# A change to a kernel

A Trainium2 kernel in Tile for eight cores. Each change is traced through the code before it is run; then its result is given, and at the end why.

## The inputs

From the reference program:

~~~python
kernel_name = 'mk_xattn_seq_d1_seqx_r4_088bf2'
~~~

The reference program's inputs, by name, type and shape, before any split over the cores:

~~~text
x: bfloat16 [8, 112, 320]
ctx_2048: bfloat16 [8, 375, 512]
fside_S_0: bfloat16 [112]
L0_xattn_W_q: bfloat16 [320, 320]
L0_xattn_W_k: bfloat16 [512, 320]
L0_xattn_W_v: bfloat16 [512, 320]
L0_xattn_W_k_ip: bfloat16 [512, 320]
L0_xattn_W_v_ip: bfloat16 [512, 320]
L0_xattn_W_out: bfloat16 [320, 320]
L0_xattn_b_out: bfloat16 [320]
~~~

## The kernel

This version passes the check below.

~~~python
import numpy as np
import ml_dtypes
from concourse import mybir
from concourse.libnrt import PhysicalAddress, get_dma_mask_from_physical, logical_to_physical_core_id
BF = mybir.dt.bfloat16
F32 = mybir.dt.float32
ACT = mybir.ActivationFunctionType
ALU = mybir.AluOpType
AX = mybir.AxisListType
ET = mybir.EngineType
S, C, T, E = 112, 320, 375, 512
H, DH, NT = 20, 16, 4
TX = T - NT
TP = 384
TCH = [(0, 128), (128, 128), (256, 115)]
TROW = [128, 128, 119]
COFF = [0, 128, 192]
CORES = ("core_a", "core_b", "hbm")
BANK = 2048
W4 = 4 * S
QP = W4 + 16
OP = 8 * S + 16
OCH = [(0, 0), (64, 64), (192, 0)]
G1H = 8
LO, HI = 1e-15, 1e15
IPLIM = 40.0
GC = 3 * H + H * NT
GOOD = int(np.float32(GC * S).view(np.int32))
def input_shard_spec():
    return {"x": (CORES, None, None), "ctx_2048": (CORES, None, None)}
def _consts():
    m = np.zeros((128, 10), np.float32)
    p = np.arange(128)
    m[:, 0] = 0.25 * ((p // 16) % 2 == 0)
    m[:, 1] = 0.25 * ((p // 16) % 2 == 1)
    m[p, 2 + p // 16] = 1.0
    return m
def kernel(tc, ins, outs):
    nc = tc.nc
    x, ctx, fs = ins["x"], ins["ctx_2048"], ins["fside_S_0"]
    wq, wk, wv = ins["L0_xattn_W_q"], ins["L0_xattn_W_k"], ins["L0_xattn_W_v"]
    wki, wvi, wo, bo = (ins["L0_xattn_W_k_ip"], ins["L0_xattn_W_v_ip"],
                        ins["L0_xattn_W_out"], ins["L0_xattn_b_out"])
    out = outs[0]
    cst_d = nc.inline_tensor(_consts().astype(ml_dtypes.bfloat16), name="cst")
    V, A, P, M = nc.vector, nc.scalar, nc.gpsimd, nc.tensor
    with tc.sbuf_pool(name="sb", bufs=1) as sb, tc.psum_pool(name="ps", bufs=1) as ps:
        def st(shape, dt, name):
            return sb.tile(shape, dt, name=name)
        cnt = [0]
        def pt(bank, shape, dt=F32):
            cnt[0] += 1
            return ps.tile(shape, dt, name=f"ps{cnt[0]}", tag=f"ps{cnt[0]}", offset=bank * BANK)
        cst = st([128, 10], BF, "cst_s")
        hm = st([128, 2], F32, "hm")
        ident = st([128, 128], BF, "ident")
        cx = st([128, 3, E], BF, "cx")
        xs = st([S, C], BF, "xs")
        wqs = st([128, 3, TP], BF, "wqs")
        wos = st([128, 3, C], BF, "wos")
        wks = st([128, 4, TP], BF, "wks")
        wvs = st([128, 4, C], BF, "wvs")
        wkis = st([128, 4, C], BF, "wkis")
        wvis = st([128, 4, C], BF, "wvis")
        fss = st([S, 1], BF, "fss")
        bos = st([1, C], BF, "bos")
        warm = st([128, 512], BF, "warm")
        tiny = st([128, 1], F32, "tiny")
        textT = st([128, 4, TP], BF, "textT")
        xT = st([128, 3, S], BF, "xT")
        qB = st([128, 2, 3, S], BF, "qB")
        kT = st([128, 3, TP], BF, "kT")
        G = st([128, 3, T], BF, "G")
        VA = st([128, 3, H, DH + 1 + NT], BF, "VA")
        ones = st([128, 128], BF, "ones")
        eall = st([128, 3, 3, OP], BF, "eall")
        pall = st([128, 5, 3, QP], BF, "pall")
        kB = st([128, 3, 32], BF, "kB")
        vB = st([128, 3, 80], BF, "vB")
        ipn = st([128, NT], F32, "ipn")
        ipr = st([128, NT], F32, "ipr")
        ipp = st([128, 2, 3, NT], F32, "ipp")
        gw = [st([128, T - i * 128], BF, f"gw{i}") for i in range(2)]
        gm = st([S, GC], BF, "gm")
        cl = st([S, H, 4], F32, "cl")
        bad = st([1, 1], F32, "bad")
        cnts = st([1, GC], F32, "cnts")
        en = [st([S, T], BF, f"en{i}") for i in range(2)]
        mx = st([S, H], F32, "mx")
        ipsq = st([128, 4, NT], BF, "ipsq")
        cm = st([128, H], F32, "cm")
        ipa = st([S, H, NT], F32, "ipa")
        vw = [st([128, C], BF, f"vw{g}") for g in range(2)]
        txt = st([S, H, DH], BF, "txt")
        pip = [st([S, 128], BF, f"pip{g}") for g in range(2)]
        fsf = st([S, 1], F32, "fsf")
        txtT = st([128, 3, S], BF, "txtT")
        pipT = [st([128, S], BF, f"pipT{g}") for g in range(2)]
        mine = st([S, C], BF, "mine")
        r4 = lambda w: w[:, :].rearrange("(c p) f -> p c f", p=128)
        for i, q in ((0, nc.sync), (1, nc.scalar), (2, nc.sync)):
            n = TROW[i]
            q.dma_start(out=cx[0:n, i, :], in_=ctx[0, i * 128:i * 128 + n, :])
        nc.scalar.dma_start(out=wks[:, :, 0:C], in_=r4(wk))
        nc.sync.dma_start(out=xs[:], in_=x[0])
        nc.sync.dma_start(out=cst[:], in_=cst_d[:, :])
        nc.sync.dma_start(out=wqs[:, 0:2, 0:C], in_=wq[0:256, :].rearrange("(c p) f -> p c f", p=128))
        nc.sync.dma_start(out=wqs[64:128, 2, 0:C], in_=wq[256:320, :])
        nc.sync.dma_start(out=wvs[:], in_=r4(wv))
        nc.sync.dma_start(out=wkis[:], in_=r4(wki))
        nc.sync.dma_start(out=wvis[:], in_=r4(wvi))
        nc.sync.dma_start(out=wos[:, 0, :], in_=wo[0:128, :])
        nc.sync.dma_start(out=wos[64:128, 1, :], in_=wo[128:192, :])
        nc.sync.dma_start(out=wos[:, 2, :], in_=wo[192:320, :])
        nc.sync.dma_start(out=fss[:], in_=fs[:].unsqueeze(1))
        nc.sync.dma_start(out=bos[:], in_=bo[:].unsqueeze(0))
        V.memset(warm[:], 0.0)
        V.memset(tiny[:], 1.0)
        P.memset(ident[:], 1.0)
        P.affine_select(ident[:], ident[:], pattern=[[-1, 128]], compare_op=ALU.is_equal, fill=0.0,
                        base=0, channel_multiplier=1)
        P.memset(textT[:, :, T:TP], 0.0)
        for i in range(2):
            P.memset(gw[i][:, 0:128], 1.0)
            P.memset(gw[i][:, 128:TX - i * 128], 2.0)
            P.memset(gw[i][:, TX - i * 128:], 1.0)
        P.memset(wqs[0:64, 2, :], 0.0)
        P.memset(ones[:], 1.0)
        P.memset(cm[:], -0.5)
        P.tensor_copy(hm[:], cst[:, 0:2])
        P.tensor_copy(wqs[:, :, C:], wqs[:, :, 256:C])
        P.tensor_copy(wks[:, :, C:], wks[:, :, 256:C])
        P.memset(VA[:, :, :, DH:DH + 1], 1.0)
        P.memset(eall[:, 0:2, :, 8 * S:], 0.0)
        P.memset(eall[:, 2, :, W4:W4 + 16], 0.0)
        P.memset(vB[:], 0.0)
        P.memset(pall[:, :, :, W4:], 0.0)
        P.memset(wos[0:64, 1, :], 0.0)
        P.memset(pip[0][:], 0.0)
        P.memset(pip[1][:], 0.0)
        P.memset(vw[0][:], 0.0)
        P.memset(vw[1][:], 0.0)
        with tc.manual_schedule(engines={ET.PE, ET.Activation, ET.DVE}):
            A.preload_act_table_set("natural_log_exp_and_others")
            A.activation(tiny[:], tiny[:], ACT.Exp)
            wp = pt(7, [128, 512])
            for _ in range(5):
                M.matmul(wp[:], lhsT=warm[:, 0:128], rhs=warm[:], start=True, stop=True)
            for i in range(3):
                n = TROW[i]
                p = pt(i, [128, 4, 128], BF)
                for c in range(4):
                    M.transpose(p[:, c, 0:n], cx[0:n, i, c * 128:(c + 1) * 128], ident[0:n, 0:n])
                (A.copy if i == 1 else V.tensor_copy)(textT[:, :, i * 128:i * 128 + n], p[:, :, 0:n])
            M.matmul(wp[:], lhsT=warm[:, 0:128], rhs=warm[:], start=True, stop=True)
            def cols(w, c, j):
                return w[:, c, 128 * j:128 * j + 128]
            def kt(j, b):
                p = pt(b, [128, TP])
                for c in range(4):
                    M.matmul(p[:], lhsT=cols(wks, c, j), rhs=textT[:, c, :], start=c == 0, stop=c == 3)
                (V.tensor_copy if j else A.copy)(kT[:, j, :], p[:])
            def gram(i, b):
                o, n = TCH[i]
                p = pt(b, [128, T - o])
                for c in range(4):
                    M.matmul(p[0:n, :], lhsT=textT[:, c, o:o + n], rhs=textT[:, c, o:T], start=c == 0, stop=c == 3)
                if i < 2:
                    V.tensor_tensor(G[0:n, i, o:], p[0:n, :], gw[i][0:n, :], ALU.mult)
                else:
                    V.tensor_copy(G[0:n, i, o:], p[0:n, :])
            def ipnorm():
                n2p = pt(2, [128, NT])
                for c in range(4):
                    M.matmul(n2p[:], lhsT=ones[:], rhs=ipsq[:, c, :], start=c == 0, stop=c == 3)
                V.tensor_scalar(ipn[:], n2p[:], 1e-24, 4.0, ALU.max, ALU.mult)
                P.tensor_tensor(ipr[:], ipn[:], cm[:, 0:NT], ALU.pow)
            def rnd(o, i):
                tt = [0, 0, 1, 1] if (o, i) == (2, 0) else [i] * 4
                p = pt(0, [128, 4, 512])
                rr = range(2, 4) if (o, i) == (2, 2) else range(4)
                for r in rr:
                    M.matmul(p[:, r, 0:2 * S].rearrange("p (e s) -> p e s", e=2),
                             lhsT=kT[32 * r:32 * r + 32, o, tt[r] * 128:tt[r] * 128 + 128],
                             rhs=qB[32 * r:32 * r + 32, :, o, :], start=True, stop=True)
                n = TCH[i][1]
                if o < 2:
                    d = eall[0:n, o, i, 0:8 * S].rearrange("p (r f) -> p r f", r=4)
                elif i == 0:
                    d = eall[0:n, o, 0:2, 0:W4].rearrange("p i (r f) -> p i r f", r=2)
                else:
                    d = eall[0:n, o, i, 0:W4].rearrange("p (r f) -> p r f", r=2)
                v = p[0:n, rr[0]:, 0:2 * S]
                A.activation(d, v.rearrange("p (i r) f -> p i r f", i=2) if (o, i) == (2, 0) else v, ACT.Exp)
            def vproj(i, b):
                o, n = TCH[i]
                p = pt(b, [128, C])
                for c in range(4):
                    M.matmul(p[0:n, :], lhsT=textT[:, c, o:o + n], rhs=wvs[:, c, :], start=c == 0, stop=c == 3)
                V.tensor_copy(VA[0:n, i, :, 0:DH], p[0:n, :].rearrange("p (h d) -> p h d", h=H))
                P.tensor_tensor(VA[0:n, i, :, DH + 1:], G[0:n, i, TX:].unsqueeze(1).broadcast_to([n, H, NT]),
                                ipr[0:n, :].unsqueeze(1).broadcast_to([n, H, NT]), ALU.mult)
            def eT(q, i, n):
                b = (q % 2) * W4
                return eall[0:n, q // 2, i, b:b + W4]
            def y(q, jj):
                oj, nj = TCH[jj]
                p = pt(4 + jj, [128, W4])
                for i in range(jj + 1):
                    n = TCH[i][1]
                    M.matmul(p[0:nj, :], lhsT=G[0:n, i, oj:oj + nj], rhs=eT(q, i, n), start=i == 0, stop=i == jj)
                V.tensor_tensor(pall[0:nj, q, jj, 0:W4], eT(q, jj, nj), p[0:nj, :], ALU.mult)
            def av(q, a, a0):
                for h in range(4):
                    b = (q % 2) * W4 + h * S
                    for i in range(3):
                        n = TCH[i][1]
                        M.matmul(a[:, a0 + h, 0:21], lhsT=eall[0:n, q // 2, i, b:b + 128], rhs=VA[0:n, i, 4 * q + h, :], start=i == 0, stop=i == 2)
            def nn(q, a, a0, ii=(0, 1, 2)):
                for h in range(4):
                    for i in ii:
                        n = TCH[i][1]
                        M.matmul(a[:, a0 + h, 21:22], lhsT=pall[0:n, q, i, h * S:h * S + 128], rhs=ones[0:n, 0:1], start=i == 0, stop=i == 2)
            def ipproj():
                p = pt(7, [128, 2, 3, NT])
                for g, w in ((0, wkis), (1, wvis)):
                    for j in range(3):
                        o = OCH[j][0] if g else COFF[j]
                        for c in range(4):
                            M.matmul(p[:, g, j, :], lhsT=w[:, c, o:o + 128], rhs=textT[:, c, TX:T], start=c == 0, stop=c == 3)
                V.tensor_copy(ipp[:], p[:])
                for j in range(3):
                    for g in range(2):
                        lo = OCH[j][1] if g else 0
                        nh = (128 - lo) // 16
                        c0 = 4 * (OCH[j][0] + lo) // 16
                        d = vB[lo:128, j, c0:c0 + nh * NT] if g else kB[:, j, :]
                        h0 = 2 + lo // 16
                        P.tensor_tensor(
                            d.rearrange("p (h m) -> p h m", m=NT),
                            ipp[lo:128, g, j, :].unsqueeze(1).broadcast_to([128 - lo, nh, NT]),
                            cst[lo:128, h0:h0 + nh].unsqueeze(2).broadcast_to([128 - lo, nh, NT]), ALU.mult)
            def ipscore():
                p = pt(7, [S, H * NT])
                for j in range(3):
                    k0 = 16 if j == 2 else 0
                    for e in range(2):
                        M.matmul(p[:, 32 * j:32 * j + 32 - k0], lhsT=qB[:, e, j, :], rhs=kB[:, j, k0:], start=e == 0, stop=e == 1)
                V.tensor_copy(ipa[:].rearrange("p h m -> p (h m)"), p[:])
                V.tensor_scalar(cl[:], ipa[:], -IPLIM, IPLIM, ALU.max, ALU.min)
                V.tensor_tensor(gm[:, 3 * H:].rearrange("p (h m) -> p h m", m=NT), cl[:], ipa[:], ALU.is_equal)
            def vwmm(g, b):
                h0, nh = (0, G1H) if g == 0 else (G1H, H - G1H)
                p = pt(b, [128, C])
                for j in range(3):
                    M.matmul(p[0:nh * NT, :], lhsT=vB[:, j, h0 * NT:(h0 + nh) * NT], rhs=wos[:, j, :], start=j == 0, stop=j == 2)
                A.copy(vw[g][0:nh * NT, :], p[0:nh * NT, :])
            class Grp:
                def __init__(self, g, h0, nh, a, tag=""):
                    self.g, self.h0, self.nh, self.a = g, h0, nh, a
                    t = lambda name, shape: st(shape, F32, f"{name}{g}{tag}")
                    self.D, self.D2, self.L, self.y, self.dn = (t(k, [S, nh]) for k in ("D", "D2", "L", "y", "dn"))
                    self.cl = t("cl", [S, nh, 2])
                    self.sm = t("sm", [S, nh, NT])
                def bc(self, v):
                    return v.unsqueeze(2).broadcast_to([S, self.nh, NT])
                def dd(self):
                    V.tensor_copy(self.D[:], self.a[0:S, :, DH])
                def rd(self):
                    V.reciprocal(self.dn[:], self.D[:])
                    V.scalar_tensor_tensor(self.D2[:], self.D[:], 1e-24, self.D[:], ALU.mult, ALU.mult)
                def text(self):
                    V.tensor_tensor(txt[:, self.h0:self.h0 + self.nh, :], self.a[0:S, :, 0:DH],
                                    self.dn[:].unsqueeze(2).broadcast_to([S, self.nh, DH]), ALU.mult)
                def rsq(self, h0, nh):
                    A.activation(self.L[:, h0:h0 + nh], self.a[0:S, h0:h0 + nh, 21], ACT.Ln)
                    A.activation(self.y[:, h0:h0 + nh], self.L[:, h0:h0 + nh], ACT.Exp, scale=-0.5)
                def good(self):
                    v = self.a[0:S, :, DH:22:21 - DH]
                    g = gm[:, 3 * self.h0:3 * (self.h0 + self.nh)].rearrange("p (h k) -> p h k", k=3)
                    V.tensor_scalar(self.cl[:], v, LO, HI, ALU.max, ALU.min)
                    V.tensor_tensor(g[:, :, 0:2], self.cl[:], v, ALU.is_equal)
                    V.tensor_tensor(g[:, :, 2], self.cl[:, :, 1], self.D2[:], ALU.is_ge)
                def sem(self):
                    V.tensor_tensor(self.sm[:], self.a[0:S, :, 17:21], self.bc(self.y[:]), ALU.mult)
                def add(self):
                    V.tensor_tensor(self.sm[:], self.sm[:], ipa[:, self.h0:self.h0 + self.nh, :], ALU.add)
                    A.activation(self.sm[:], self.sm[:], ACT.Exp)
                def tot(self):
                    V.tensor_reduce(self.dn[:], self.sm[:], AX.X, ALU.add)
                def inv(self):
                    V.reciprocal(self.dn[:], self.dn[:])
                def prob(self):
                    V.scalar_tensor_tensor(pip[self.g][:, 0:self.nh * NT].rearrange("p (h m) -> p h m", m=NT),
                                           self.sm[:], fsf[:, 0:1], self.bc(self.dn[:]), ALU.mult, ALU.mult)
                def safe_y(self):
                    V.tensor_copy(self.D[:], self.a[0:S, :, DH])
                    V.reciprocal(self.dn[:], self.D[:])
                    V.tensor_tensor(self.L[:], self.a[0:S, :, 21], self.dn[:], ALU.mult)
                    V.tensor_tensor(self.L[:], self.L[:], self.dn[:], ALU.mult)
                    V.tensor_scalar(self.L[:], self.L[:], 1e-24, None, ALU.max)
                    P.tensor_tensor(self.y[:], self.L[:], cm[0:S, 0:self.nh], ALU.pow)
                    V.tensor_tensor(self.y[:], self.y[:], self.dn[:], ALU.mult)
                def safe_add(self):
                    V.tensor_tensor(self.sm[:], self.sm[:], ipa[:, self.h0:self.h0 + self.nh, :], ALU.add)
                    V.tensor_reduce(self.D2[:], self.sm[:], AX.X, ALU.max)
                    V.tensor_tensor(self.sm[:], self.sm[:], self.bc(self.D2[:]), ALU.subtract)
                    A.activation(self.sm[:], self.sm[:], ACT.Exp)
            tf = txt[:].rearrange("p h d -> p (h d)")
            def res(po):
                for k in range(2):
                    f = slice(160 * k, 160 * k + 160)
                    M.matmul(po[k][:], lhsT=ident[0:S, 0:S], rhs=xs[:, f], start=True, stop=False)
                    M.matmul(po[k][:], lhsT=ones[0:1, 0:S], rhs=bos[:, f], start=False, stop=False)
            def acc(po, l, r, stop=False):
                for k in range(2):
                    M.matmul(po[k][:], lhsT=l, rhs=r[:, 160 * k:160 * k + 160], start=False, stop=stop)
            def outT(b, src, dst, eng):
                p = pt(b, [128, len(src), S], BF)
                for j, t in enumerate(src):
                    M.transpose(p[:, j, :], t, ident[0:S, 0:S])
                for j, t in enumerate(dst):
                    eng(t, p[:, j, :])
            V.tensor_tensor(ipsq[:], textT[:, :, TX:T], textT[:, :, TX:T], ALU.mult)
            kt(0, 4)
            p = pt(3, [128, 3, S], BF)
            for j in range(3):
                M.transpose(p[:, j, :], xs[:, COFF[j]:COFF[j] + 128], ident[0:S, 0:S])
            V.tensor_copy(xT[:], p[:])
            gram(2, 5)
            ipnorm()
            q0 = pt(7, [128, S])
            q1 = pt(6, [128, 2, S])
            for j in range(3):
                for k in range(3):
                    M.matmul(q1[:, j - 1, :] if j else q0[:], lhsT=cols(wqs, k, j), rhs=xT[:, k, :],
                             start=k == 0, stop=k == 2)
            for e in range(2):
                V.tensor_scalar(qB[:, e, 0, :], q0[:], hm[:, e:e + 1], None, ALU.mult)
            for e in range(2):
                A.activation(qB[:, e, 1:3, :], q1[:], ACT.Copy, scale=hm[:, e:e + 1])
            gram(0, 4)
            rnd(0, 0)
            gram(1, 7)
            kt(1, 5)
            rnd(0, 1)
            vproj(0, 4)
            kt(2, 6)
            rnd(0, 2)
            vproj(1, 7)
            vproj(2, 5)
            rnd(1, 0)
            y(0, 0), y(0, 2)
            rnd(1, 1)
            ipproj()
            y(0, 1)
            rnd(1, 2)
            y(1, 0), y(1, 2)
            ipscore()
            rnd(2, 0)
            y(1, 1)
            a1 = pt(7, [128, G1H, 22])
            av(0, a1, 0)
            nn(0, a1, 0)
            rnd(2, 2)
            y(2, 0), y(2, 1)
            av(1, a1, 4)
            nn(1, a1, 4)
            g1 = Grp(0, 0, G1H, a1)
            g1.rsq(0, G1H)
            a2 = pt(0, [128, H - G1H, 22])
            g2 = Grp(1, G1H, H - G1H, a2)
            y(2, 2)
            g1.dd()
            g1.rd()
            av(2, a2, 0)
            y(3, 0), y(3, 1)
            nn(2, a2, 0)
            g1.text()
            g1.sem()
            g1.add()
            y(3, 2)
            av(3, a2, 4)
            av(4, a2, 8)
            y(4, 0)
            nn(3, a2, 4)
            g1.tot()
            g1.inv()
            y(4, 1)
            g2.rsq(0, 8)
            g2.dd()
            y(4, 2)
            vwmm(0, 1)
            vwmm(1, 2)
            nn(4, a2, 8)
            V.tensor_copy(fsf[:], fss[:])
            g1.prob()
            g2.rsq(8, 4)
            g2.rd()
            g2.sem()
            g2.text()
            g2.add()
            g2.good()
            g1.good()
            txtp = lambda: outT(4, [tf[:, 0:128], pip[0][:]], [txtT[:, 0, :], pipT[0][:]], A.copy)
            txtq = lambda: outT(5, [tf[:, 64:192], tf[:, 192:320]], [txtT[:, 1, :], txtT[:, 2, :]], A.copy)
            txtp()
            txtq()
            fp = pt(6, [1, GC])
            M.matmul(fp[:], lhsT=ones[0:S, 0:1], rhs=gm[:], start=True, stop=True)
            A.activation(cnts[:], fp[:], ACT.Copy, accum_out=bad[:])
            g2.tot()
            g2.inv()
            g2.prob()
            good = nc.values_load(bad[:].bitcast(mybir.dt.int32), engines=(ET.PE, ET.Activation, ET.DVE, ET.Pool))
            with tc.If(good < GOOD):
                k = 0
                for o in range(3):
                    for r in range(2 if o == 2 else 0, 4):
                        for e in range(2):
                            h = 16 + 2 * (r - 2) + e if o == 2 else 8 * o + 2 * r + e
                            x0 = (2 * (r - 2) + e if o == 2 else 2 * r + e) * S
                            k += 1
                            p = pt(1 + k % 2, [S, T])
                            M.matmul(p[:], lhsT=qB[32 * r:32 * r + 32, e, o, :], rhs=kT[32 * r:32 * r + 32, o, 0:T],
                                     start=True, stop=True)
                            V.tensor_reduce(mx[:, h:h + 1], p[:, 0:TX], AX.X, ALU.max)
                            V.tensor_scalar(mx[:, h:h + 1], mx[:, h:h + 1], -1.0, None, ALU.mult)
                            A.activation(en[k % 2][:], p[:], ACT.Exp, bias=mx[:, h:h + 1])
                            pT = pt(3, [128, 3, S], BF)
                            for i in range(3):
                                c, n = TCH[i]
                                M.transpose(pT[0:n, i, :], en[k % 2][:, c:c + n], ident[0:S, 0:S])
                                V.tensor_copy(eall[0:n, o, i, x0:x0 + S], pT[0:n, i, :])
                b1, b2 = pt(7, [128, G1H, 22]), pt(0, [128, H - G1H, 22])
                s1, s2 = Grp(0, 0, G1H, b1, "s"), Grp(1, G1H, H - G1H, b2, "s")
                for q in range(5):
                    for jj in range(3):
                        y(q, jj)
                    av(q, b2 if q > 1 else b1, 4 * q - (G1H if q > 1 else 0))
                    nn(q, b2 if q > 1 else b1, 4 * q - (G1H if q > 1 else 0))
                for g in (s1, s2):
                    g.safe_y()
                    g.text()
                    g.sem()
                    g.safe_add()
                    g.tot()
                    g.inv()
                    g.prob()
                txtp()
                txtq()
            po = [pt(k, [S, 160]) for k in (1, 3)]
            res(po)
            for j in range(3):
                acc(po, txtT[:, j, :], wos[:, j, :])
            acc(po, pipT[0][:], vw[0][:])
            outT(7, [pip[1][:]], [pipT[1][:]], V.tensor_copy)
            acc(po, pipT[1][:], vw[1][:], stop=True)
            A.copy(mine[:, 0:160], po[0][:])
            V.tensor_copy(mine[:, 160:320], po[1][:])
        every = st([S, 7, C], BF, "every")
        P.memset(every[:], 0.0)
        nc.scalar.dma_start(out=out[0], in_=mine[:])
        with tc.collective(replica_groups=[list(range(8))], shared_outs=[every[:]], sems=1) as cc:
            (recv,) = cc.sems
            for arm in tc.SwitchCoreId([ET.Pool]):
                me, node = arm.logical % 8, arm.node_id_4
                phys = [logical_to_physical_core_id(arm.logical - me + r, node) for r in range(8)]
                mask = [get_dma_mask_from_physical(f, phys[0]) for f in phys]
                if me:
                    root = PhysicalAddress.from_phys(phys[0], node_id=node)
                    cc.remote_dma(every[:, me - 1, :], mine[:], remote_sem=recv, pid=root.pnc, routing_id=root.rid,
                                  dma_engine_mask=mask[me])
                else:
                    cc.wait_entry_barrier(synchronizes=[every[:]])
                    cc.wait_inc(recv, sum(m.bit_count() for m in mask[1:]), acquire=[every[:]])
        nc.sync.dma_start(out=out[1:8].rearrange("b s c -> s b c"), in_=every[:])
~~~

## The check

Each version is built for the chip and then run in the instruction-level simulator with its race detector on. The run must end, and the outputs must be finite and agree with the reference within bounds. A version can fail by a data race, a semaphore race, a deadlock, NaN or inf, wrong values, a read of memory that it has not written, or a refusal by the build. The simulator fills memory that was never written with NaN and refuses most reads of bytes that still belong to an earlier tile. Tile gives a tile its slot at its first write; tiles of one tag take their slots in the order in which the code first writes them, while other ready work may be reordered; a deadlock over slots is found when the kernel is built. The race detector takes semaphore waits and drains, with what follows from them, as order. Queue order serves between TensorE's matmuls and transposes, except in the row-tile case below; on another engine it does not order a compute instruction's write after an earlier compute instruction's read, whatever the distance. It also counts as data races, when nothing orders them, two engines on one PSUM bank and 32-partition quadrant, reads included; two matmuls from different row tiles of one tiling mode into one bank and quadrant; and two Pool instructions in which different Q7 cores both read or both write the same 16 partitions, the cores being counted from each operand's start partition. A wait on an engine's compute instruction covers its earlier compute instructions. Most reads of SBUF or PSUM bytes last written under another tensor's name are refused, padding included.

## Change 1, to the kernel above

~~~diff
--- before.py
+++ after.py
@@ -97,6 +97,7 @@
         txtT = st([128, 3, S], BF, "txtT")
         pipT = [st([128, S], BF, f"pipT{g}") for g in range(2)]
         mine = st([S, C], BF, "mine")
+        safe = st([S, C], BF, "safe")
         r4 = lambda w: w[:, :].rearrange("(c p) f -> p c f", p=128)
         for i, q in ((0, nc.sync), (1, nc.scalar), (2, nc.sync)):
             n = TROW[i]
@@ -412,6 +413,17 @@
             g2.tot()
             g2.inv()
             g2.prob()
+            po = [pt(k, [S, 160]) for k in (1, 3)]
+            def proj():
+                res(po)
+                for j in range(3):
+                    acc(po, txtT[:, j, :], wos[:, j, :])
+                acc(po, pipT[0][:], vw[0][:])
+                outT(7, [pip[1][:]], [pipT[1][:]], V.tensor_copy)
+                acc(po, pipT[1][:], vw[1][:], stop=True)
+            proj()
+            A.copy(mine[:, 0:160], po[0][:])
+            V.tensor_copy(mine[:, 160:320], po[1][:])
             good = nc.values_load(bad[:].bitcast(mybir.dt.int32), engines=(ET.PE, ET.Activation, ET.DVE, ET.Pool))
             with tc.If(good < GOOD):
                 k = 0
@@ -449,18 +461,13 @@
                     g.prob()
                 txtp()
                 txtq()
-            po = [pt(k, [S, 160]) for k in (1, 3)]
-            res(po)
-            for j in range(3):
-                acc(po, txtT[:, j, :], wos[:, j, :])
-            acc(po, pipT[0][:], vw[0][:])
-            outT(7, [pip[1][:]], [pipT[1][:]], V.tensor_copy)
-            acc(po, pipT[1][:], vw[1][:], stop=True)
-            A.copy(mine[:, 0:160], po[0][:])
-            V.tensor_copy(mine[:, 160:320], po[1][:])
+                proj()
+                for k in range(2):
+                    V.tensor_copy(safe[:, 160 * k:160 * k + 160], po[k][:])
+                P.tensor_copy(mine[:], safe[:])
         every = st([S, 7, C], BF, "every")
         P.memset(every[:], 0.0)
-        nc.scalar.dma_start(out=out[0], in_=mine[:])
+        nc.sync.dma_start(out=out[0], in_=mine[:])
         with tc.collective(replica_groups=[list(range(8))], shared_outs=[every[:]], sems=1) as cc:
             (recv,) = cc.sems
             for arm in tc.SwitchCoreId([ET.Pool]):
~~~

### Trace

1. The hunks, in order.
 - New SBUF tile `safe`, [112, 320] bf16, 640 bytes per partition.
 - `po` (PSUM banks 1 and 3) is created before the `If`. `proj()` holds the old projection. It is called once before the `If`, and its result goes to `mine` through ScalarE and VectorE.
 - Inside the `If`, after `txtp()` and `txtq()`, `proj()` runs again on the same `po`. Its result goes to `safe`, then through Pool to `mine`. The block after the `If` is removed.
 - The `out[0]` store moves from the scalar queue to the sync queue.

2. Space and legality. 640 bytes is small growth. The largest tiles are `eall` (3·3·912·2 = 16416 bytes) and `pall` (5·3·464·2 = 13920 bytes), so the total stays far from the limit. `P.tensor_copy(mine[:], safe[:])` is SBUF to SBUF, so the Trainium skill's PSUM rule that GpSimd has no PSUM access is kept. VectorE reads `po[k]` in PSUM and writes bf16 to SBUF, which is legal.

3. The first `proj()`: who wrote its inputs?
 - `txtT` and `pipT[0]` come from `txtp()` and `txtq()`. `vw[0]` and `vw[1]` come from `vwmm`, and rows beyond 32 or 48 come from the Pool memsets. `pip[1]` comes from `g2.prob()` just before.
 - All have the same names as before, and each is written before the call.
 - `pipT[1]` is written by `outT(7, ...)` before the last `acc`.

4. Does bank 1, 3 or 7 still hold something at the first `proj()`?
 - Bank 1: the last user is `vwmm(0,1)`, read out by `A.copy(vw[0]...)`.
 - Bank 3: the last user is `rnd(2,2)`, whose [128,4,512] tile spans banks 0 to 3 and is read by one Exp.
 - Bank 7: `a1` is last read by `g1.good()`, which comes earlier.
 - Every earlier tile has its last access before the new tile's first write, so each can be released in time.

5. Accumulation. `res` opens each bank with `start=True` over all 160 columns, and the next matmuls add. The two halves are in different banks, so neither start clears the other's bits. The second `proj()` starts with `start=True` again, so stale bits do no harm. Arithmetic closes here.

6. Lifetime of `po`. Before the change it was first written after the `If` and last read by the two copies to `mine`. Now the first write is `M.matmul(po[k][:], ..., start=True)` before the `If`, and the last read is `V.tensor_copy(safe[:, 160 * k:...], po[k][:])` at the end of the `If` body. Both are the same two tile objects, since `po` is built once. The release of a tile depends on all its accessors, so banks 1 and 3 stay with `po` until the end of the body.

7. What is written to banks 1 and 3 between those points?
 - Trip 1: `k` becomes 1, so `pt(1 + k % 2, [S, T])` is bank 2, and `pT = pt(3, ...)` is bank 3.
 - Trip 2: `k` = 2, so `p` is at bank 1 (375·4 = 1500 bytes from its start), over `po[0]`'s 640 bytes.
 - A middle trip, `k` = 10: bank 1 and bank 3. The last trip, `k` = 20: bank 1 and bank 3.
 - `pT` is [128,3,112] bf16, 672 bytes at the start of bank 3, over `po[1]`.
 - New tiles are therefore first written on bytes whose owner is still to be used.

8. Can the tags separate them? Each `pt` makes a fresh tag, but `offset=bank * BANK` fixes the address. There is no second slot to take.
 - The first `pT` transpose needs `po[1]`'s place, which is released only after the copy into `safe`.
 - That copy follows the second `proj()`, which needs `txtT`. The chain is `txtp()`, then `g.text()`, then `av`, then `eall`, then the `V.tensor_copy` out of `pT`.
 - So `pT` waits on `po`'s release, and `po`'s last access waits on `pT`. The chain is a cycle of data dependencies, and no reordering breaks it.

9. Is the branch not being taken at run time an escape? Slots are given out while the kernel is built, and the body is scheduled whether or not `good < GOOD` holds. Only an allocator that lets fixed-offset tiles overlap while both are live, with plain address dependencies, would escape. The second `res` rewrites all of `po` before it is read, so such an allocator would give right values.

10. Does the earlier code show such overlap? Bank 7 goes wp, q0, gram(1), vproj(1), ipproj, ipscore, a1, each finished before the next. `a2` holds bank 0 while others use 1 to 6. `b1` and `b2` are written after `a1` and `a2` are last read. No tile there is used again after another has taken its bank, so the printed lines do not show that the overlap is allowed.

11. The rest. `mine` gets a Pool write inside the `If`, after the ScalarE and VectorE writes, and the store and `remote_dma` follow it; Tile tracks these. `engines=` includes Pool. The sync-queue store precedes the `every` store, touches other rows of `out`, and waits for nothing that follows it.

12. Weighing. The values, operands and store order hold. The one structural fault is that `po` is live across a body that takes its banks 1 and 3 for new tiles and then uses `po` again. Slots given at first write and released after all accessors make that a cycle, found at build on every schedule. The remaining doubt is how fixed-offset tiles are treated. The forecast is a deadlock over slots.

Verdict before the run: it deadlocks (chance of passing: 30 in 100).

### Result

The version deadlocked.

~~~text
concourse.bass_interp.DeadlockException: Deadlock detected!
Tile ps54_682 (needed by I-683, InstMatmult from kernel.py::445) is waiting for a slot of tag 'ps54' (without tag= or offset=, a tile's tag is its name) of pool 'ps' (bufs=1); live tiles on the bytes of that tag's free slots: ps51_650.
If tiles on the same bytes must be live at the same time, give one of them other bytes, for example with offset= or a larger ring window.
Core 0, ins I-684, InstTensorCopy from kernel.py::446 deadlocked waiting for instruction I-683, InstMatmult from kernel.py::445 to complete in instruction I-684
Core 0, ins I-685, InstMatmult from kernel.py::445 deadlocked waiting for instruction I-684, InstTensorCopy from kernel.py::446 to complete in instruction I-685
Core 0, ins I-685, InstMatmult from kernel.py::445 deadlocked waiting for instruction I-683, InstMatmult from kernel.py::445 to start in instruction I-685
Core 0, ins I-686, InstTensorCopy from kernel.py::446 deadlocked waiting for instruction I-685, InstMatmult from kernel.py::445 to complete in instruction I-686
Core 0, ins I-686, InstTensorCopy from kernel.py::446 deadlocked waiting for instruction I-684, InstTensorCopy from kernel.py::446 to start in instruction I-686
Core 0, ins I-687, InstMatmult from kernel.py::445 deadlocked waiting for instruction I-684, InstTensorCopy from kernel.py::446 to complete in instruction I-687
Core 0, ins I-687, InstMatmult from kernel.py::445 deadlocked waiting for instruction I-685, InstMatmult from kernel.py::445 to start in instruction I-687
Core 0, ins I-688, InstTensorCopy from kernel.py::446 deadlocked waiting for instruction I-684, InstTensorCopy fr
~~~

## Trying a fix

Step 8 found it: `ps51_650` is `po[1]` on bank 3, and `ps54_682`, needed by I-683, is the first `pT`. `po[0]` would block trip 2's `p` on bank 1 likewise. Each `proj()` call must own fresh `po` tiles, so the first pair ends before the body.

~~~diff
--- before.py
+++ after.py
@@ -414,6 +414,6 @@
             g2.inv()
             g2.prob()
-            po = [pt(k, [S, 160]) for k in (1, 3)]
             def proj():
+                po = [pt(k, [S, 160]) for k in (1, 3)]
                 res(po)
                 for j in range(3):
@@ -422,5 +422,6 @@
                 outT(7, [pip[1][:]], [pipT[1][:]], V.tensor_copy)
                 acc(po, pipT[1][:], vw[1][:], stop=True)
-            proj()
+                return po
+            po = proj()
             A.copy(mine[:, 0:160], po[0][:])
             V.tensor_copy(mine[:, 160:320], po[1][:])
@@ -462,5 +463,5 @@
                 txtp()
                 txtq()
-                proj()
+                po = proj()
                 for k in range(2):
                     V.tensor_copy(safe[:, 160 * k:160 * k + 160], po[k][:])
~~~

The first `po` pair is now last read by the copies to `mine`, ahead of every `p` and `pT`; the second pair is first written after their last reads. Both start with `start=True`, and no SBUF is added. The remaining risk is the join: the store on `nc.sync`, an engine outside `engines=`, must follow a Pool write to `mine` inside the `If`. Tile should track that, so passing is likely. Chance of passing: 77 in 100.

The patched version passed the check.

The run confirms that separate `po` pairs remove the cycle, and no fault shows at the join or the sync-queue store. Nothing printed tells whether that run entered the `If` body, so the second `proj()` and the Pool write to `mine` may not have been exercised. The patched version was not run on a chip. The patch cures the fault for the check, keeps the whole change and gives up nothing. "Each `proj()` call must own fresh `po` tiles" is too strong: moving the body's `p` and `pT` off banks 1 and 3 would also part them.

## Why change 1 failed

The rule, that tiles on the same bytes may not be live together, comes from the message. In the original kernel the same `pT` lines were safe because `po` was first written after the `If`, when every `p` and `pT` of the body had been read for the last time.

On a chip. The build stops while the instructions are being ordered, so no program exists and nothing reaches a chip.

The trace in hindsight. Steps 6 to 8 decided it. Step 7's figures recount: trip 1 uses banks 2 and 3, trip 2 banks 1 and 3, and there are 20 trips; 1500, 672 and 640 bytes are right.

Step 10's "`a2` holds bank 0 while others use 1 to 6" is loose: from the first write of `a2` to `g2.good()`, the tiles first written use banks 1, 2, 4, 5 and 6, and none takes bank 3. Its conclusion does not depend on that.

The doubt in steps 9 and 12, whether fixed-offset tiles might overlap while live, is settled: the build refuses it. The like conflict on bank 1, from trip 2, was not shown by a run of its own; the patched version removes both.

To carry over. When a helper is called more than once, check where its tiles are created: a tile object reused by a later call stays live between the calls, so list every tile placed by `offset=` on its bytes in between. The first write of each waits for the last use of the reused tile, and the build deadlocks if that use needs what the waiting tile produces.
